# Three-layer CIN kernel with hand-placed semaphores: symmetric layer 0, split-precision layer 1, per-sample pair sums for layer 2

A Trainium2 kernel in raw Bass, reviewed for correctness before it was run.

## The reference

~~~python
import numpy as np
import jax
import jax.numpy as jnp
def _softmax(x, axis=-1):
    return jax.nn.softmax(x, axis=axis)
def _gelu(x):
    return jax.nn.gelu(x, approximate=True)
def _silu(x):
    return jax.nn.silu(x)
def _sigmoid(x):
    return jax.nn.sigmoid(x)
def _layernorm(x, axis=-1, eps=1e-5):
    m = jnp.mean(x, axis=axis, keepdims=True)
    v = jnp.var(x, axis=axis, keepdims=True)
    return (x - m) / jnp.sqrt(v + eps)
def _scatter_add(tgt, idx, src, axis=0):
    return tgt.at[idx].add(src)
def _segment_sum(src, seg, n):
    return jax.ops.segment_sum(src, seg, n)
kernel_name = 'mk_rec_standalone_d1_rec_c916c6'
def setup_inputs(seed: int = 0):
    np.random.seed(seed)
    _w = jnp.asarray
    def _rec_inputs():
        import jax
        import jax.numpy as jnp
        _rk = jax.random.key(seed)
        r_embedded_features = -0.000611745 + 1.00059 * jax.random.normal(jax.random.fold_in(_rk, 1), (1024, 39, 16), jnp.float32)
        return r_embedded_features
    r_embedded_features = _rec_inputs()
    def _L0_rec_setup():
        import jax, jax.numpy as jnp
        import numpy as np
        B, F0, D = (4096, 39, 16)
        CIN = [128, 128, 128]
        def _cin_layer(X0, Xi, W, b):
            H = W.shape[0]
            F0_, Fi = (X0.shape[1], Xi.shape[1])
            Wr = W.reshape(H, F0_, Fi)
            return jnp.einsum('hjk,bjd,bkd->bhd', Wr, X0, Xi) + b[None, :, None]
        key = jax.random.key(seed)
        ks = jax.random.split(key, 4)
        x = jax.random.normal(ks[0], (B, F0, D), dtype=jnp.float32)
        fields = [F0] + CIN
        inp = {'embedded_features': x}
        for i in range(len(CIN)):
            cin = F0 * fields[i]
            cout = fields[i + 1]
            kw = jax.random.fold_in(ks[1], i)
            inp[f'W{i}'] = jax.random.normal(kw, (cout, cin), dtype=jnp.float32) / np.sqrt(cin)
            inp[f'b{i}'] = jnp.zeros((cout,), dtype=jnp.float32)
        return inp
    _L0_rec_all = _L0_rec_setup()
    _L0_rec_in = {k: v for k, v in _L0_rec_all.items() if k in ('W0', 'b0', 'W1', 'b1', 'W2', 'b2', )}
    del _L0_rec_all
    return {
        "r_embedded_features": r_embedded_features,
        "L0_rec_W0": _L0_rec_in["W0"],
        "L0_rec_b0": _L0_rec_in["b0"],
        "L0_rec_W1": _L0_rec_in["W1"],
        "L0_rec_b1": _L0_rec_in["b1"],
        "L0_rec_W2": _L0_rec_in["W2"],
        "L0_rec_b2": _L0_rec_in["b2"],
    }
def reference(r_embedded_features, L0_rec_W0, L0_rec_b0, L0_rec_W1, L0_rec_b1, L0_rec_W2, L0_rec_b2):
    import jax
    import jax.numpy as jnp
    def _L0_rec_ref(embedded_features, W0, b0, W1, b1, W2, b2):
        import jax, jax.numpy as jnp
        import numpy as np
        B, F0, D = (4096, 39, 16)
        CIN = [128, 128, 128]
        def _cin_layer(X0, Xi, W, b):
            H = W.shape[0]
            F0_, Fi = (X0.shape[1], Xi.shape[1])
            Wr = W.reshape(H, F0_, Fi)
            return jnp.einsum('hjk,bjd,bkd->bhd', Wr, X0, Xi) + b[None, :, None]
        X0 = embedded_features
        Ws = [(W0, b0), (W1, b1), (W2, b2)]
        Xi = X0
        res = []
        for W, b in Ws:
            Xi = _cin_layer(X0, Xi, W, b)
            res.append(Xi.sum(axis=2))
        return jnp.concatenate(res, axis=1)
    y = _L0_rec_ref(r_embedded_features, L0_rec_W0, L0_rec_b0, L0_rec_W1, L0_rec_b1, L0_rec_W2, L0_rec_b2)
    return y
_drawn_inputs = setup_inputs
def setup_inputs(seed=0):
    import zlib
    import numpy as np
    out = dict(_drawn_inputs(seed))
    spreads = {'L0_rec_b0': (0.0, 0.1), 'L0_rec_b1': (0.0, 0.1), 'L0_rec_b2': (0.0, 0.1)}
    factors = {}
    for name, (base, spread) in spreads.items():
        noise = np.random.default_rng([zlib.crc32(name.encode()), seed]).standard_normal(out[name].shape)
        drawn = base * np.exp(spread * noise) if base else spread * noise
        out[name] = jnp.asarray(drawn.astype(out[name].dtype))
    for name, factor in factors.items():
        out[name] = (out[name] * factor).astype(out[name].dtype)
    return out
~~~

## The kernel

A first version; none has passed the check yet.

The kernel computes the three pooled CIN layers for 1024 samples in 32 blocks of 512 columns, preparing layer 0 of the next block while layer 1 of the current block runs. Layer 0 uses the symmetry of the field products: 20 cyclic shifts of the 39 fields, three to a matmul group. Layer 1 splits x1 and W1 into float32r high and low parts and shares the weighting of its ten chunks per tile between the scalar and vector engines, with GpSimd adding the partial sums. Only the embedding sum of layer 2 is needed, so x2 is contracted with a block-diagonal x0 first and W2 is applied to the resulting pair sums; an extra column of ones yields the layer 1 output.

~~~python
from contextlib import ExitStack
import concourse.bass as bass
import numpy as np
from concourse import mybir
P = 128
BATCH, FIELDS, EMB = 1024, 39, 16
HID = 128
COLS = BATCH * EMB
TILE_B = P // EMB
MACRO = 512
TILES = MACRO // P
MACROS = COLS // MACRO
STEPS = MACROS // 2
STEP_B = 2 * TILES * TILE_B
COPIES = P // FIELDS
SHIFTS = (FIELDS + 1) // 2
GROUPS = -(-SHIFTS // COPIES)
LOW = 64
CJ = 4
CHUNKS = -(-FIELDS // CJ)
JX = FIELDS + 1
ACT_CHUNKS = (1, 3, 6, 8)
DVE_CHUNKS = tuple(c for c in range(CHUNKS) if c not in ACT_CHUNKS)
NA, ND = len(ACT_CHUNKS), len(DVE_CHUNKS)
MC = TILES * CHUNKS
BANKS = 4
SEL_AT = [3 + 9 * g // 2 for g in range(GROUPS)]
SUM_AT = [s + 4 for s in SEL_AT]
T_AT = 6
SAVE_AT = 8
R_AT = 3
F32 = mybir.dt.float32
F32R = mybir.dt.float32r
ALU = mybir.AluOpType
ACT = mybir.ActivationFunctionType
AX_X = mybir.AxisListType.X
def first_at(chunks, at):
    return min(t * CHUNKS + c for t in range(TILES) for c in chunks if t * CHUNKS + c >= at)
def cin_kernel(nc, x_sel, x_rep, x_row, spread, own, w0a, w0b, w1, w2, b0, b1, b2, out):
    with ExitStack() as ctx:
        def sb(name, shape, dt=F32):
            return ctx.enter_context(nc.sbuf_tensor(name, shape, dt))
        def psum(name, shape):
            return ctx.enter_context(nc.psum_tensor(name, shape, F32))
        def sem(name):
            return ctx.enter_context(nc.semaphore(name))
        y = [psum(f"y{b}", [P, CJ, HID]) for b in range(BANKS)]
        spread_ps = psum("spread_ps", [P, MACRO])
        x1_ps = psum("x1_ps", [P, MACRO])
        pair_ps = psum("pair_ps", [P, JX, TILE_B])
        r_ps = psum("r_ps", [P, STEP_B])
        w0_a = sb("w0_a", [P, GROUPS, HID])
        w0_b = sb("w0_b", [P, GROUPS, HID])
        w0_s = sb("w0_s", [P, GROUPS, HID])
        w1_f = sb("w1_f", [P, FIELDS, HID])
        w1_h = sb("w1_h", [P, FIELDS, HID], F32R)
        w1_l = sb("w1_l", [P, FIELDS, HID], F32R)
        w2_s = sb("w2_s", [P, FIELDS, HID])
        spread_f = sb("spread_f", [P, GROUPS, P])
        spread_r = sb("spread_r", [P, GROUPS, P], F32R)
        own_s = sb("own_s", [P, TILE_B])
        b0_s = sb("b0_s", [P, 1])
        b0_16 = sb("b0_16", [P, 1])
        b1_row = sb("b1_row", [P, HID])
        b2_s = sb("b2_s", [P, 1])
        b2_16 = sb("b2_16", [P, 1])
        xs_f = [sb(f"xs_f{p}", [P, MACRO]) for p in range(2)]
        xs_r = [sb(f"xs_r{p}", [P, MACRO], F32R) for p in range(2)]
        xr = [sb(f"xr{p}", [P, MACRO]) for p in range(2)]
        xn = [sb(f"xn{p}", [P, TILES, JX]) for p in range(2)]
        z = [sb(f"z{p}", [P, MACRO]) for p in range(2)]
        x1_h = [sb(f"x1_h{p}", [P, MACRO], F32R) for p in range(2)]
        x1_l = [sb(f"x1_l{p}", [P, MACRO], F32R) for p in range(2)]
        acc_d = [sb(f"acc_d{p}", [P, CJ, HID]) for p in range(2)]
        acc_a = [sb(f"acc_a{p}", [P, CJ, HID]) for p in range(2)]
        prod = [sb(f"prod{p}", [P, CJ, HID]) for p in range(NA - 1)]
        x2 = [sb(f"x2_{p}", [P, HID]) for p in range(2)]
        diag = [sb(f"diag{p}", [P, JX, TILE_B]) for p in range(2)]
        pair = sb("pair", [P, JX, STEP_B])
        out0 = sb("out0", [P, BATCH + MACRO // EMB])
        out1 = sb("out1", [P, STEP_B + BATCH])
        out2 = sb("out2", [P, STEP_B + BATCH])
        s_consts = sem("s_consts")
        s_w1 = [sem(f"s_w1_{q}") for q in range(CHUNKS)]
        s_w2 = sem("s_w2")
        s_x = [sem(f"s_x{p}") for p in range(2)]
        s_xn = [sem(f"s_xn{p}") for p in range(2)]
        s_spread = sem("s_spread")
        s_w0 = sem("s_w0")
        s_w1h = sem("s_w1h")
        s_w1l = sem("s_w1l")
        s_b16 = sem("s_b16")
        s_zero = sem("s_zero")
        s_xhi = sem("s_xhi")
        s_xlo = sem("s_xlo")
        s_sel = sem("s_sel")
        s_z = sem("s_z")
        s_sum0 = sem("s_sum0")
        s_x1h = sem("s_x1h")
        s_x1l = sem("s_x1l")
        s_out0 = sem("s_out0")
        s_y = [sem(f"s_y{b}") for b in range(BANKS)]
        s_dve = sem("s_dve")
        s_act = sem("s_act")
        s_chain = sem("s_chain")
        s_x2 = sem("s_x2")
        s_diag = sem("s_diag")
        s_pair = sem("s_pair")
        s_pair_sb = sem("s_pair_sb")
        s_r = sem("s_r")
        s_out1 = sem("s_out1")
        s_out2 = sem("s_out2")
        s_last = sem("s_last")
        s_store = sem("s_store")
        block = ctx.enter_context(nc.Block())
        CHAIN = NA + 1
        def dve_through(tile, c):
            return ND * (tile + 1) + DVE_CHUNKS.index(c) + 1
        def act_through(tile, c):
            return NA * (tile + 1) + ACT_CHUNKS.index(c) + 1
        @block.sync
        def _(sp):
            def load_x(g, par):
                sp.dma_start(xs_f[par][:, :], x_sel[:, bass.ds(g * MACRO, MACRO)]).then_inc(s_x[par], 16)
                sp.dma_start(xr[par][:, :], x_rep[:, bass.ds(g * MACRO, MACRO)]).then_inc(s_x[par], 16)
            def load_xn(g, par):
                sp.dma_start(xn[par][:, :, :].rearrange("p t j -> p (t j)"),
                             x_row[bass.ds(g * P, P), :]).then_inc(s_xn[par], 16)
            load_x(0, 0)
            for dst, src in ((spread_f[:, :, :], spread), (w0_a[:, :, :], w0a), (w0_b[:, :, :], w0b)):
                sp.dma_start(dst.rearrange("p g m -> p (g m)"), src).then_inc(s_consts, 16)
            sp.dma_start(own_s[:, :], own).then_inc(s_consts, 16)
            sp.dma_start(b0_s[:, :], b0.rearrange("(h o) -> h o", o=1)).then_inc(s_consts, 16)
            sp.dma_start(b2_s[:, :], b2.rearrange("(h o) -> h o", o=1)).then_inc(s_consts, 16)
            sp.dma_start(b1_row[:, :], b1.rearrange("(o h) -> o h", o=1).to_broadcast([P, HID])).then_inc(s_consts, 16)
            load_xn(0, 0)
            w1_v = w1.rearrange("k (j h) -> k j h", h=HID)
            for q in range(CHUNKS):
                js = slice(CJ * q, min(CJ * q + CJ, FIELDS))
                sp.dma_start(w1_f[:, js, :], w1_v[:, js, :]).then_inc(s_w1[q], 16)
            sp.dma_start(w2_s[:, :, :].rearrange("p j h -> p (j h)"), w2).then_inc(s_w2, 16)
            with sp.Fori(0, STEPS) as i:
                for a in range(2):
                    g, par = 2 * i + a + 1, (a + 1) % 2
                    sp.wait_ge(s_sum0, g - 1)
                    load_x(g, par)
                    sp.wait_ge(s_dve, TILES * ND * (g - 1) + ND)
                    sp.wait_ge(s_act, TILES * NA * (g - 1) + NA)
                    sp.wait_ge(s_diag, TILES * (g - 1) + 1)
                    load_xn(g, par)
            sp.wait_ge(s_last, 1)
            sp.dma_start(out[0], out0[:, 0:BATCH]).then_inc(s_store, 16)
            sp.wait_ge(s_out1, STEPS + 1)
            sp.dma_start(out[1], out1[:, STEP_B:]).then_inc(s_store, 16)
            sp.wait_ge(s_out2, STEPS + 1)
            sp.dma_start(out[2], out2[:, STEP_B:]).then_inc(s_store, 16)
            sp.wait_ge(s_store, 48)
        @block.tensor
        def _(pe):
            def spread_fields(g, par, t):
                if t == 0:
                    pe.wait_ge(s_xlo, g + 1)
                pe.matmul(spread_ps[:, :], spread_r[:, t, :], xs_r[par][:, :],
                          start=True, stop=True).then_inc(s_sel, 1)
            def sum_products(g, par, t):
                pe.wait_ge(s_z, GROUPS * g + t + 1)
                if t == 0:
                    pe.wait_ge(s_out0, g)
                last = pe.matmul(x1_ps[:, :], w0_s[:, t, :], z[t % 2][:, :],
                                 start=(t == 0), stop=(t == GROUPS - 1))
                if t == GROUPS - 1:
                    last.then_inc(s_sum0, 1)
            def layer1(i, a, t, c):
                q = (a * TILES + t) * CHUNKS + c
                bank = q % BANKS
                tile, before = 2 * TILES * i + (q - BANKS) // CHUNKS, (q - BANKS) % CHUNKS
                if before in ACT_CHUNKS:
                    pe.wait_ge(s_act, act_through(tile, before))
                else:
                    pe.wait_ge(s_dve, dve_through(tile, before))
                js = slice(CJ * c, min(CJ * c + CJ, FIELDS))
                n = js.stop - js.start
                hi = x1_h[a][:, t * P:t * P + P]
                lo = x1_l[a][:, t * P:t * P + P]
                pe.matmul(y[bank][:, 0:n, :], hi, w1_h[:, js, :], start=True, stop=False)
                pe.matmul(y[bank][:, 0:n, :], hi, w1_l[:, js, :], start=False, stop=False)
                pe.matmul(y[bank][:, 0:n, :], lo, w1_h[:, js, :], start=False, stop=True).then_inc(s_y[bank], 1)
            def pair_sums(tile, par):
                pe.wait_ge(s_x2, tile + 2)
                pe.wait_ge(s_diag, tile + 2)
                pe.wait_ge(s_pair_sb, tile + 1)
                pe.matmul(pair_ps[:, :, :], x2[par][:, :], diag[par][:, :, :],
                          start=True, stop=True).then_inc(s_pair, 1)
            def layer2(i):
                pe.wait_ge(s_pair_sb, 2 * TILES * i + 1)
                pe.wait_ge(s_out2, i)
                for j in range(FIELDS):
                    last = pe.matmul(r_ps[:, :], w2_s[:, j, :], pair[:, j, :],
                                     start=(j == 0), stop=(j == FIELDS - 1))
                last.then_inc(s_r, 1)
            pe.wait_ge(s_spread, 1)
            pe.wait_ge(s_w0, 1)
            for t in range(GROUPS):
                spread_fields(0, 0, t)
                sum_products(0, 0, t)
            pe.wait_ge(s_w1h, CHUNKS)
            pe.wait_ge(s_w1l, CHUNKS)
            pe.wait_ge(s_w2, 16)
            pe.wait_ge(s_zero, 1)
            with pe.Fori(0, STEPS) as i:
                for a in range(2):
                    g = 2 * i + a + 1
                    pe.wait_ge(s_x1l, g)
                    for t in range(TILES):
                        for c in range(CHUNKS):
                            r = t * CHUNKS + c
                            if r in SUM_AT:
                                sum_products(g, 1 - a, SUM_AT.index(r))
                            if r in SEL_AT:
                                spread_fields(g, 1 - a, SEL_AT.index(r))
                            if c == T_AT:
                                u = a * TILES + t
                                pair_sums(2 * TILES * i + u - 1, (u + 1) % 2)
                            if (a, t, c) == (0, 1, R_AT):
                                layer2(i)
                            layer1(i, a, t, c)
            pair_sums(TILES * MACROS - 1, 1)
            layer2(STEPS)
        @block.scalar
        def _(act):
            def round_x(g, par, loads):
                act.wait_ge(s_x[par], loads)
                if not isinstance(g, int):
                    act.wait_ge(s_sum0, g - 1)
                act.activation(xs_r[par][:, :], xs_f[par][:, :], ACT.Copy).then_inc(s_xhi, 1)
            def round_x1(g, par):
                act.wait_ge(s_sum0, g + 1)
                act.activation(x1_h[par][:, :], x1_ps[:, :], ACT.Identity, bias=b0_s[:, 0:1]).then_inc(s_x1h, 1)
            def weigh(i, a, t, c):
                q = (a * TILES + t) * CHUNKS + c
                bank, use = q % BANKS, 2 * MC // BANKS * i + q // BANKS
                tile = 2 * TILES * i + a * TILES + t
                k = ACT_CHUNKS.index(c)
                if k == 0:
                    act.wait_ge(s_x2, tile)
                    dst = acc_a[t % 2]
                else:
                    act.wait_ge(s_chain, CHAIN * tile + k)
                    dst = prod[k - 1]
                act.wait_ge(s_y[bank], use + 1)
                for s in range(CJ):
                    last = act.activation(dst[:, s, :], y[bank][:, s, :], ACT.Copy,
                                          scale=xn[a][:, t, CJ * c + s:CJ * c + s + 1])
                last.then_inc(s_act, 1)
            def save_pair(tile, u):
                act.wait_ge(s_pair, tile + 2)
                act.activation(pair[:, :, TILE_B * u:TILE_B * u + TILE_B], pair_ps[:, :, :],
                               ACT.Copy).then_inc(s_pair_sb, 1)
            act.wait_ge(s_consts, 7 * 16)
            act.activation(spread_r[:, :, :], spread_f[:, :, :], ACT.Copy).then_inc(s_spread, 1)
            act.activation(prod[-1][:, 0, 0:TILE_B], own_s[:, :], ACT.Copy).then_inc(s_act, NA)
            round_x(0, 0, 32)
            for q in range(CHUNKS):
                js = slice(CJ * q, min(CJ * q + CJ, FIELDS))
                act.wait_ge(s_w1[q], 16)
                act.activation(w1_h[:, js, :], w1_f[:, js, :], ACT.Copy).then_inc(s_w1h, 1)
                if q == CHUNKS // 2:
                    round_x1(0, 0)
            act.wait_ge(s_zero, 1)
            with act.Fori(0, STEPS) as i:
                for a in range(2):
                    g = 2 * i + a + 1
                    act.wait_ge(s_xn[a], 16 * i + 16)
                    round_x(g, 1 - a, 32 * (i + a) + 32)
                    for t in range(TILES):
                        for c in ACT_CHUNKS:
                            r = t * CHUNKS + c
                            if r == first_at(ACT_CHUNKS, SUM_AT[-1] + 1):
                                round_x1(g, 1 - a)
                            if c == SAVE_AT:
                                u = a * TILES + t
                                if u == 1:
                                    act.wait_ge(s_out1, i + 1)
                                save_pair(2 * TILES * i + u - 1, (u - 1) % (2 * TILES))
                            weigh(i, a, t, c)
            save_pair(TILES * MACROS - 1, 2 * TILES - 1)
        @block.vector
        def _(dve):
            def product(g, par, t):
                dve.wait_ge(s_sel, GROUPS * g + t + 1)
                dve.tensor_tensor(z[t % 2][:, :], spread_ps[:, :], xr[par][:, :], ALU.mult).then_inc(s_z, 1)
            def low_x1(g, par):
                dve.wait_ge(s_x1h, g + 1)
                dve.scalar_tensor_tensor(out=x1_l[par][:, :], in0=x1_ps[:, :], scalar=b0_s[:, 0:1],
                                         in1=x1_h[par][:, :].bitcast(F32), op0=ALU.add,
                                         op1=ALU.subtract).then_inc(s_x1l, 1)
            def sum_x1(g):
                dve.tensor_reduce(out0[:, bass.ds(g * (MACRO // EMB), MACRO // EMB)],
                                  x1_ps[:, :].rearrange("h (b d) -> h b d", d=EMB), AX_X,
                                  ALU.add).then_inc(s_out0, 1)
            def weigh(i, a, t, c):
                q = (a * TILES + t) * CHUNKS + c
                bank, use = q % BANKS, 2 * MC // BANKS * i + q // BANKS
                tile = 2 * TILES * i + a * TILES + t
                k = DVE_CHUNKS.index(c)
                acc = acc_d[t % 2]
                if k == 0:
                    dve.wait_ge(s_x2, tile)
                else:
                    dve.wait_ge(s_dve, ND * (tile + 1) + k)
                dve.wait_ge(s_y[bank], use + 1)
                n = min(CJ, FIELDS - CJ * c)
                for s in range(n):
                    x = xn[a][:, t, CJ * c + s:CJ * c + s + 1]
                    if k == 0 and s > 0:
                        last = dve.tensor_scalar(acc[:, s, :], y[bank][:, s, :], x, None, ALU.mult)
                    else:
                        last = dve.scalar_tensor_tensor(out=acc[:, s, :], in0=y[bank][:, s, :], scalar=x,
                                                        in1=acc[:, s, :] if k else b1_row[:, :],
                                                        op0=ALU.mult, op1=ALU.add)
                last.then_inc(s_dve, 1)
            def save_out(i):
                dve.wait_ge(s_pair_sb, 2 * TILES * i + 1)
                dve.tensor_scalar(out1[:, bass.ds(i * STEP_B, STEP_B)], pair[:, FIELDS, :], 1.0, None,
                                  ALU.mult).then_inc(s_out1, 1)
            def save_out2(i):
                dve.wait_ge(s_r, i + 1)
                dve.tensor_scalar(out2[:, bass.ds(i * STEP_B, STEP_B)], r_ps[:, :], b2_16[:, 0:1], None,
                                  ALU.add).then_inc(s_out2, 1)
            dve.memset(pair[:, :, :], 0.0).then_inc(s_zero, 1)
            dve.memset(acc_d[1][:, 0, 0:2], 0.0).then_inc(s_dve, ND)
            dve.wait_ge(s_consts, 7 * 16)
            dve.tensor_tensor(w0_s[:, :, :], w0_a[:, :, :], w0_b[:, :, :], ALU.add).then_inc(s_w0, 1)
            dve.tensor_scalar(b0_16[:, :], b0_s[:, :], float(EMB), None, ALU.mult).then_inc(s_b16, 1)
            dve.tensor_scalar(b2_16[:, :], b2_s[:, :], float(EMB), None, ALU.mult).then_inc(s_b16, 1)
            dve.wait_ge(s_x[0], 32)
            for t in range(GROUPS):
                product(0, 0, t)
            low = 0
            for q in range(CHUNKS):
                js = slice(CJ * q, min(CJ * q + CJ, FIELDS))
                dve.wait_ge(s_w1h, q + 1)
                dve.tensor_tensor(w1_l[:, js, :], w1_f[:, js, :], w1_h[:, js, :].bitcast(F32),
                                  ALU.subtract).then_inc(s_w1l, 1)
            low_x1(0, 0)
            sum_x1(0)
            dve.wait_ge(s_b16, 2)
            with dve.Fori(0, STEPS) as i:
                for a in range(2):
                    g = 2 * i + a + 1
                    dve.wait_ge(s_xn[a], 16 * i + 16)
                    dve.wait_ge(s_x[1 - a], 32 * (i + a) + 32)
                    for t in range(TILES):
                        for c in DVE_CHUNKS:
                            r = t * CHUNKS + c
                            for k in range(GROUPS):
                                if r == first_at(DVE_CHUNKS, SEL_AT[k]):
                                    product(g, 1 - a, k)
                            if r == first_at(DVE_CHUNKS, SUM_AT[-1] + 2):
                                low_x1(g, 1 - a)
                                sum_x1(g)
                            if (a, t, c) == (0, 1, 2):
                                save_out(i)
                            if (a, t, c) == (0, 1, 7):
                                save_out2(i)
                            weigh(i, a, t, c)
            dve.wait_ge(s_out0, MACROS + 1)
            dve.tensor_scalar(out0[:, 0:BATCH], out0[:, 0:BATCH], b0_16[:, 0:1], None, ALU.add).then_inc(s_last, 1)
            save_out(STEPS)
            save_out2(STEPS)
        @block.gpsimd
        def _(pool):
            def low_x(g, par):
                pool.wait_ge(s_xhi, g + 1)
                pool.tensor_tensor(xs_r[par][LOW:, :], xs_f[par][LOW:, :], xs_r[par][LOW:, :].bitcast(F32),
                                   ALU.subtract).then_inc(s_xlo, 1)
            def add(out_, in0, in1, done):
                pool.wait_ge(s_chain, done)
                return pool.tensor_tensor(out_, in0, in1, ALU.add)
            pool.memset(x2[1][:, :], 0.0).then_inc(s_x2, 1)
            pool.memset(diag[1][:, :, :], 0.0).then_inc(s_diag, 1)
            pool.memset(acc_a[1][:, 0, 0:2], 0.0).then_inc(s_chain, CHAIN)
            pool.wait_ge(s_x[0], 32)
            low_x(0, 0)
            pool.wait_ge(s_consts, 7 * 16)
            with pool.Fori(0, STEPS) as i:
                for a in range(2):
                    g = 2 * i + a + 1
                    pool.wait_ge(s_x[1 - a], 32 * (i + a) + 32)
                    low_x(g, 1 - a)
                    pool.wait_ge(s_xn[a], 16 * i + 16)
                    for t in range(TILES):
                        tile = 2 * TILES * i + a * TILES + t
                        par = t % 2
                        pool.wait_ge(s_pair, tile)
                        pool.tensor_tensor(diag[par][:, :, :],
                                           xn[a][:, t, :].unsqueeze(2).to_broadcast([P, JX, TILE_B]),
                                           own_s[:, :].unsqueeze(1).to_broadcast([P, JX, TILE_B]),
                                           ALU.mult).then_inc(s_diag, 1)
                        whole = acc_a[par][:, :, :]
                        chained = CHAIN * (tile + 1)
                        for k in range(NA - 1):
                            pool.wait_ge(s_act, act_through(tile, ACT_CHUNKS[k + 1]))
                            add(whole, whole, prod[k][:, :, :], chained + k).then_inc(s_chain, 1)
                        pool.wait_ge(s_dve, dve_through(tile, DVE_CHUNKS[-1]))
                        add(whole, whole, acc_d[par][:, :, :], chained + NA - 1).then_inc(s_chain, 1)
                        add(acc_a[par][:, 0:2, :], acc_a[par][:, 0:2, :], acc_a[par][:, 2:4, :],
                            chained + NA).then_inc(s_chain, 1)
                        add(x2[par][:, :], acc_a[par][:, 0, :], acc_a[par][:, 1, :],
                            chained + CHAIN).then_inc(s_x2, 1)
def kernel(r_embedded_features, L0_rec_W0, L0_rec_b0, L0_rec_W1, L0_rec_b1, L0_rec_W2, L0_rec_b2):
    import concourse.bacc as bacc
    from concourse.bass_utils import run_bass_kernel_spmd
    x = np.asarray(r_embedded_features)
    f32 = x.dtype
    columns = x.transpose(1, 0, 2).reshape(FIELDS, COLS)
    pad = MACRO
    x_sel = np.zeros((P, COLS + pad), f32)
    x_sel[:FIELDS, :COLS] = columns
    x_sel[LOW:LOW + FIELDS, :COLS] = columns
    x_rep = np.zeros((P, COLS + pad), f32)
    x_rep[:COPIES * FIELDS, :COLS] = np.tile(columns, (COPIES, 1))
    x_row = np.zeros((MACROS + 1, P, TILES, JX), f32)
    x_row[:MACROS, :, :, :FIELDS] = x.transpose(0, 2, 1).reshape(MACROS, TILES, P, FIELDS).transpose(0, 2, 1, 3)
    x_row[:, :, :, FIELDS] = 1.0
    w0 = np.asarray(L0_rec_W0).reshape(HID, FIELDS, FIELDS)
    spread = np.zeros((P, GROUPS, P), f32)
    w0a = np.zeros((P, GROUPS, HID), f32)
    w0b = np.zeros((P, GROUPS, HID), f32)
    for t in range(GROUPS):
        for c in range(COPIES):
            shift = COPIES * t + c
            if shift >= SHIFTS:
                continue
            for k in range(FIELDS):
                row, other = c * FIELDS + k, (k + shift) % FIELDS
                spread[other, t, row] = spread[LOW + other, t, row] = 1.0
                w0a[row, t] = w0[:, k, other]
                if shift:
                    w0b[row, t] = w0[:, other, k]
    own = np.repeat(np.eye(TILE_B, dtype=f32), EMB, axis=0)
    def by_k(w):
        return w.reshape(HID, FIELDS, HID).transpose(2, 1, 0).reshape(HID, FIELDS * HID)
    given = {
        "x_sel": x_sel, "x_rep": x_rep, "x_row": x_row.reshape((MACROS + 1) * P, TILES * JX),
        "spread": spread.reshape(P, -1), "own": own, "w0a": w0a.reshape(P, -1), "w0b": w0b.reshape(P, -1),
        "w1": by_k(np.asarray(L0_rec_W1)), "w2": by_k(np.asarray(L0_rec_W2)),
        "b0": np.asarray(L0_rec_b0), "b1": np.asarray(L0_rec_b1), "b2": np.asarray(L0_rec_b2),
    }
    given = {name: np.ascontiguousarray(a) for name, a in given.items()}
    nc = bacc.Bacc("TRN2", target_bir_lowering=False, num_devices=1)
    aps = [nc.dram_tensor(name, a.shape, mybir.dt.from_np(a.dtype), kind="ExternalInput").ap()
           for name, a in given.items()]
    out = nc.dram_tensor("out", (3, HID, BATCH), F32, kind="ExternalOutput").ap()
    cin_kernel(nc, *aps, out)
    got = run_bass_kernel_spmd(nc, [given], core_ids=[0]).results[0]["out"]
    return got.transpose(2, 0, 1).reshape(BATCH, 3 * HID)
~~~

## The check

The check is the build for the chip, then a run in the instruction-level simulator with its race detector on. The run must end, and the outputs must be finite and agree with the reference within bounds. The ways it can end:

A. it passes
B. a data race: two accesses to the same memory (SBUF, PSUM or DRAM) that nothing orders, a PSUM bank conflict among them
C. a semaphore race: a wait that different increments can meet, or an increment or clear that is not ordered with a wait and can change what the wait sees
D. deadlock or hang: instructions wait on each other for ever, whether the build finds the cycle, the simulator stops, or the run times out
E. NaN or inf turns up in an output or on the way
F. wrong values: finite, but they differ from the reference by more than the check allows
G. a read of memory that was never written or still holds another tile's data, or an access out of bounds
H. the build refuses the kernel: no space, an operand or instruction that the hardware rules do not allow, or a check of the builder such as low-precision accumulation
I. the chip stops the program with an error

## The review, before the run

**y banks.** PE writes chunk q into bank `q % BANKS` after waiting for the weighing of q-4. At i=0 the first four waits are s_act≥3, s_dve≥5, s_act≥4 and s_dve≥6. The seeds `then_inc(s_act, NA)` and `then_inc(s_dve, ND)` meet them. Each bank has 20 uses per step, which matches `2 * MC // BANKS * i`. Chunk 9 has three fields, belongs to DVE, and DVE reads only `n` slots. Safe.

**spread_ps and z.** SEL_AT is [3,7,12,16,21,25,30] and SUM_AT is [7,11,16,20,25,29,34]. At equal r the sum is issued first. Sum t waits for product t before spread t+1 overwrites `spread_ps`. Product t+2 waits for a spread issued after sum t, so `z[t % 2]` is free. DVE takes the products at r = 4, 7, 12, 17, 22, 25, 30, each before the sum that needs it. No cycle.

**x1_ps, x1_h, x1_l.** Sum 0 of block g waits `s_out0 >= g`. ACT rounds at r=36 after `s_sum0`; DVE takes the low part and the reduction at r=37 after `s_x1h`. ACT and DVE reads of the bank are therefore ordered. The old x1 halves were last read by PE before that `s_sum0`. Safe.

**Accumulators.** `s_chain` starts at 5 and gains 5 per tile. ACT reuses `prod[k-1]` at 5·tile+k, exactly the previous tile's add. `acc_a` and `acc_d` wait `s_x2 >= tile`, meaning tile-2 is finished. Dependent vector and GpSimd steps wait on their own counters. The seed writes into `acc_d[1]`, `acc_a[1]` and `prod[-1]` are ordered before reuse through the tile 0 waits.

**Pair and layer 2.** `pair_sums` begins at tile -1 on zeroed `x2[1]` and `diag[1]`, so tile T leaves s_pair and s_pair_sb at T+2. GpSimd waits `s_pair >= tile` before reusing `diag` and `x2`. Layer 2 reads `pair` at r=13; ACT overwrites column block 0 only after `s_out1` and after `pair_sums(8i)`, which PE issues later than layer 2. The last counts are 129 for pairs and 17 for s_r, s_out1 and s_out2. All are reached.

**Loads.** `s_x` waits are 32(i+a)+32, and both DMAs must land. `load_x(g)` waits until block g-2 is summed. `load_xn(g)` waits for 24(g-1)+6, 16(g-1)+4 and 4(g-1)+1. Block 32 reads zero padding and writes out0's spare 32 columns. Its `xn` load is never waited for, but nothing reads or reuses it.

**Layout and values.** Rows and columns both run b·16+d. Shifts 0 to 19 cover each unordered field pair once, with w0b absent at shift 0. b1 enters once per row and is summed 16 times; b0 and b2 are multiplied by 16. High and low float32r parts drop only low×low. The NaN fill is covered: padded rows are loaded, `pair` is cleared, and unwritten slots are not read.

**Space.** SBUF use is about 165 KB per partition, within the roughly 208 KiB usable per the Trainium skill's SBUF page. About 50 semaphores are used.

**Least trust: `pair_ps` and `r_ps`.** They hold 1280 and 256 bytes per partition. The budget of eight PSUM tensors assumes one bank each. If the allocator packed both into one bank, `pair_sums(8i)` on PE and `save_out2(i)` on DVE would touch that bank with no order between them. The Trainium skill's PSUM page makes that a collision even at disjoint columns. No line pins the bank. A smaller doubt is builder acceptance: compute increments of 4, 5 and 6, ACT.Copy with a per-partition scale, and float32r output from GpSimd.

Every count and reuse traced closes, leaving only allocator and builder questions.

A 0.63, B 0.13, C 0.04, D 0.04, E 0.01, F 0.04, G 0.02, H 0.08, I 0.01

Forecast: A.

## The result

The version failed with a data race.

~~~text
RaceCondition: Serialization hazard (Pool instruction with Q7 core 4 writing SBUF partitions 64-79 then Pool instruction with Q7 core 0 writing SBUF partitions 64-79): the earlier instruction is Pool instruction #7 and engine Pool is only synchronized with Pool instructions through #4 when the current instruction issues; two Q7 cores both reading, or both writing, the same 16 SBUF partitions at the same time can corrupt data and hang the Pool engine (seen on trn2 hardware). Make the Pool engine wait for the earlier instruction's completion before it issues the current one.
Earlier instruction:
I-1951 :  PL Memset out=[dt.float32@acc_a1_set:[[512, 128], [1, 2]]] mode=Const constant=0  update:S[s_chain]+=5
Current instruction:
I-1954 :  PL TensorTensor wait:S[s_xhi]>=1 out=[dt.float32r@xs_r0_set+32768:[[512, 64], [1, 512]]] in=[dt.float32@xs_f0_set+32768:[[512, 64], [1, 512]], dt.float32@xs_r0_set+32768:[[512, 64], [1, 512]]] op=AluOpType.subtract  update:S[s_xlo]++1
~~~

## The repair

A later version passed the same check. Against the failing version:

~~~diff
--- before.py
+++ after.py
@@ -66,6 +66,7 @@
         b2_16 = sb("b2_16", [P, 1])
         xs_f = [sb(f"xs_f{p}", [P, MACRO]) for p in range(2)]
         xs_r = [sb(f"xs_r{p}", [P, MACRO], F32R) for p in range(2)]
+        xs_l = sb("xs_l", [P, MACRO])
         xr = [sb(f"xr{p}", [P, MACRO]) for p in range(2)]
         xn = [sb(f"xn{p}", [P, TILES, JX]) for p in range(2)]
         z = [sb(f"z{p}", [P, MACRO]) for p in range(2)]
@@ -93,6 +94,7 @@
         s_zero = sem("s_zero")
         s_xhi = sem("s_xhi")
         s_xlo = sem("s_xlo")
+        s_xs = sem("s_xs")
         s_sel = sem("s_sel")
         s_z = sem("s_z")
         s_sum0 = sem("s_sum0")
@@ -159,7 +161,7 @@
         def _(pe):
             def spread_fields(g, par, t):
                 if t == 0:
-                    pe.wait_ge(s_xlo, g + 1)
+                    pe.wait_ge(s_xs, g + 1)
                 pe.matmul(spread_ps[:, :], spread_r[:, t, :], xs_r[par][:, :],
                           start=True, stop=True).then_inc(s_sel, 1)
             def sum_products(g, par, t):
@@ -233,6 +235,9 @@
                 if not isinstance(g, int):
                     act.wait_ge(s_sum0, g - 1)
                 act.activation(xs_r[par][:, :], xs_f[par][:, :], ACT.Copy).then_inc(s_xhi, 1)
+            def place_low(g, par):
+                act.wait_ge(s_xlo, g + 1)
+                act.activation(xs_r[par][LOW:, :], xs_l[LOW:, :], ACT.Copy).then_inc(s_xs, 1)
             def round_x1(g, par):
                 act.wait_ge(s_sum0, g + 1)
                 act.activation(x1_h[par][:, :], x1_ps[:, :], ACT.Identity, bias=b0_s[:, 0:1]).then_inc(s_x1h, 1)
@@ -260,6 +265,7 @@
             act.activation(spread_r[:, :, :], spread_f[:, :, :], ACT.Copy).then_inc(s_spread, 1)
             act.activation(prod[-1][:, 0, 0:TILE_B], own_s[:, :], ACT.Copy).then_inc(s_act, NA)
             round_x(0, 0, 32)
+            place_low(0, 0)
             for q in range(CHUNKS):
                 js = slice(CJ * q, min(CJ * q + CJ, FIELDS))
                 act.wait_ge(s_w1[q], 16)
@@ -275,6 +281,8 @@
                     for t in range(TILES):
                         for c in ACT_CHUNKS:
                             r = t * CHUNKS + c
+                            if r == ACT_CHUNKS[1]:
+                                place_low(g, 1 - a)
                             if r == first_at(ACT_CHUNKS, SUM_AT[-1] + 1):
                                 round_x1(g, 1 - a)
                             if c == SAVE_AT:
@@ -372,7 +380,7 @@
         def _(pool):
             def low_x(g, par):
                 pool.wait_ge(s_xhi, g + 1)
-                pool.tensor_tensor(xs_r[par][LOW:, :], xs_f[par][LOW:, :], xs_r[par][LOW:, :].bitcast(F32),
+                pool.tensor_tensor(xs_l[:, :], xs_f[par][:, :], xs_r[par][:, :].bitcast(F32),
                                    ALU.subtract).then_inc(s_xlo, 1)
             def add(out_, in0, in1, done):
                 pool.wait_ge(s_chain, done)
~~~

## Which parts matter

Each of these was run through the same check:

- only the part of the repair at lines 69 to 69 (from `xr = [sb(f"xr{p}", [P, MACRO]) for p in range(2)]`) of the failing version: failed with a data race, as before
- only the part of the repair at lines 96 to 96 (from `s_sel = sem("s_sel")`) of the failing version: failed with a data race, as before
- the repair without its part at lines 162 to 162 (from `pe.wait_ge(s_xlo, g + 1)`) of the failing version: failed with a data race ("RaceCondition: Single-core race (core 0) / READ(xs_r0) without proper synchronization with prior op WRITE(xs_r0) which is Activation instruction #4, but this READ is only synchronized with Activation instructions through #3. / Prior Instruction I-937 : ACT Activation wait:S[s_xlo]>=1 out=[dt.float32r@xs_r0_set+32768:[[512, 64], [1, 512]]] in=[dt.float32@xs_l_set+32768:[[512, 64], [1, 512]], 0, 1, 0] func=ActivationFunctionType.Copy  update:S[s_xs]++1")
- the repair without its part at lines 263 to 263 (from `for q in range(CHUNKS):`) of the failing version: deadlocked ("DeadlockException: Deadlock detected! / simulate(): machine quiescent with 25 timeline(s) still parked — deadlock: /   core 0 I-1349: parked on SemWait { wait: SyncWait { sync_type: semaphore, id: 125, ant_name: Some("s_sel"), wait_mode: sem_ge_imm, wait_value: Some(1), wait_reg: None }, receive_overhead_ns: 7 }")
- the repair without its part at lines 278 to 375 (from `if r == first_at(ACT_CHUNKS, SUM_AT[-1] + 1):`) of the failing version: read memory that it had not written, or went out of bounds ("RuntimeError: Attempt to read data for sbuf tensor xs_l (id: 25) accessed memory that's uninitialized")

## Why

The message names no shared bytes. One instruction writes `acc_a1`, the other `xs_r0`. What collides is the 16 partitions 64-79, written by two different Q7 cores.

**The two instructions.** The earlier one is `pool.memset(acc_a[1][:, 0, 0:2], 0.0)`. Its output is 128 partitions from 0, so core 4 writes 64-79. The current one is `low_x(0, 0)`, which writes `xs_r[par][LOW:, :]`. The printed offset 32768 at 512 elements a row is partition 64, with 64 partitions. The message has core 0 writing 64-79 there. The fitting reading is that cores are counted from the operand's start partition, so cores 0-3 do rows 64-127.

**Nothing orders them.** Between the two stand `pool.wait_ge(s_x[0], 32)`, raised by the x loads, and `pool.wait_ge(s_xhi, g + 1)`, raised by ACT's `round_x`. For block 0 neither depends on a Pool instruction. The memset's increment goes to `s_chain`, which Pool first waits on inside the loop. Core 0 may therefore start `low_x` while core 4 is still in the memset.

**The same pattern recurs in the loop.** `low_x(g, 1 - a)` follows the previous tile's full-width `x2` add with no wait on `s_x2`. The first `diag` product of the block follows `low_x` with no wait on `s_xlo`. Its `pool.wait_ge(s_pair, tile)` concerns a pair sum that PE issues before the spread of block g, so it does not cover `low_x(g)`. These places are read from the code; the run stopped at the first.

**What removes it.** The change to `low_x` does: it now covers `[:, :]` and writes `xs_l`. Every Pool instruction then spans all 128 partitions, so each core stays on its own 16. This is a cure by construction, although no wait was added between the memset and `low_x`. The output needs its own tensor because a full-width subtract in place would destroy the high parts in rows 0-63.

**What the rest does.** It carries the result back:
- `place_low` on ACT copies `xs_l[LOW:, :]` into `xs_r` and raises `s_xs`.
- PE must wait on `s_xs`. With `s_xlo` kept there, PE's read of `xs_r0` raced with the ACT write.
- `place_low(0, 0)` must stand before ACT's loop. Without it PE stops in its prologue at the first `spread_fields`, on `s_xs`. ACT stops at `round_x1(0, 0)`, before its loop, on `s_sum0`, which PE raises only after that spread. The parked `s_sel` >= 1 wait matches DVE's `product(0, 0, 0)`.
- The declarations of `xs_l` and `s_xs` alone changed nothing, as two runs show.

One `xs_l` suffices: `low_x(g + 1)` waits for `s_xhi` from `round_x(g + 1)`, which ACT issues after `place_low(g)`.

**Not settled.** The `low_x` change was never isolated. Its run also dropped the loop's `place_low`, and ended on the uninitialised read of `xs_l` by the remaining `place_low(0, 0)`. Why that run did not report the Pool hazard is not shown. Keeping the 64-row subtract and adding waits on Pool's own completions before and after each `low_x` would follow the message's advice; not run.

## On a chip

It could do harm: the tool's message says that two Q7 cores writing the same 16 partitions at once can corrupt data and hang the Pool engine, seen on trn2 hardware. The Trainium skill's GPSIMD page supports the ordering half, since a core starts the next Pool instruction without waiting for the others. Whether the memset and `low_x` really overlap in time on a chip is not shown.

## The review in hindsight

The review gave B 0.13, but for `pair_ps` and `r_ps` sharing a bank, which is not the race that came. The sentence "Dependent vector and GpSimd steps wait on their own counters." is right as far as it goes, but it covers only steps linked by data. The review nowhere asks whether unrelated Pool instructions need an order.

`xs_r` has no entry of its own; GpSimd's write to it appears only as a doubt over dtype, "float32r output from GpSimd". Listing Pool's instructions by start partition would have shown the odd one: `low_x` reads and writes `[LOW:, :]`, which starts at 64, while the operands of all the other Pool instructions start at 0 and span 128. A search for a Pool wait between `memset(acc_a[1]...)` and `low_x(0, 0)` would have found only `s_x[0]` and `s_xhi`, neither raised by Pool.

The skill's GPSIMD page says consecutive Pool instructions are no barrier between cores. Its plain mapping of core k to 16k..16k+15, which it also states for `tensor_tensor`, does not predict core 0 on 64-79; that comes from the tool's message. The review's other counts met no contradiction in the runs.

## What to carry to other kernels

On GpSimd, list the start partition and height of every instruction. Where one starts off partition 0 next to full-width ones, a different Q7 core may serve the same 16 partitions, and where both cores read, or both write, them, Pool must wait for the earlier completion even when the two touch different tensors. Keeping all Pool operands full width and letting another engine place the half is one way that passed here. When a second engine takes over the last write to a buffer, move the consumer's wait to that engine's semaphore and supply the prologue's copy as well.
